# A change to a kernel

A Trainium2 kernel in raw Bass. Each change is traced through the code before it is run; then its result is given, and at the end why.

## The inputs

From the reference program:

~~~python
kernel_name = 'mk_flamingo_gated_d1_seqx_r4_97c036'
~~~

The reference program's inputs, by name, type and shape:

~~~text
x: float32 [2, 1024, 256]
ctx_1024: float32 [2, 77, 256]
mask_BxS2_bk0: bool [2, 77]
g_xattn: float32 [1]
g_ffn: float32 [1]
L0_xattn_Wq: float32 [256, 256]
L0_xattn_bq: float32 [256]
L0_xattn_Wk: float32 [512, 256]
L0_xattn_bk: float32 [512]
L0_xattn_Wfc: float32 [256, 256]
L0_xattn_bfc: float32 [256]
L0_ffn_k0: bool [512, 1024]
L0_ffn_k1: bool [1024, 1024]
L0_ffn_k2: bool [1024, 256]
L0_ffn_s0: float32 []
L0_ffn_s1: float32 []
L0_ffn_s2: float32 []
~~~

## The kernel

This version passes the check below. Lines that stand in the diff are not repeated here, as marked.

~~~python
from contextlib import ExitStack
import numpy as np
import concourse.bass as bass
from concourse import mybir
P = 128
B, S, D, L, H = 2, 1024, 256, 77, 1024
CHUNK = 512
NC = B * S // CHUNK
CB = S // CHUNK
T = CHUNK // P
KD = D // P
KH = H // P
# ... lines 13 to 18 stand in the diff
W1_SCALE = 2.0 ** -10
# ... lines 20 to 29 stand in the diff
    out_rows = out.rearrange("(c p t) d -> p c t d", c=NC, p=P)
    ctx = ExitStack()
    with ctx:
        def sb(name, shape, dt=f32):
            return ctx.enter_context(nc.sbuf_tensor(name, shape, dt))
        def sem(name):
            return ctx.enter_context(nc.semaphore(name))
# ... lines 37 to 43 stand in the diff
        bfc_sb = sb("bfc_sb", [L, D])
        mask_sb = sb("mask_sb", [P, BL], u8)
        scal = sb("scal", [P, 5])
        k0_sb = sb("k0_sb", [P, 2 * KD, H], u8)
# ... lines 48 to 53 stand in the diff
        ident = sb("ident", [P, P])
        ones = sb("ones", [P, P])
        wq_mean = sb("wq_mean", [P, 2, KD])
        wqc = sb("wqc", [P, KD, D])
        bq_wide = sb("bq_wide", [P, KD, P])
        KT = sb("KT", [P, KD, BL])
        VT = sb("VT", [P, KD, BL])
        G = sb("G", [P, KD, NC, L])
        key_bias = sb("key_bias", [P, NC, L])
        V2 = sb("V2", [L, NC, D])
        gates = sb("gates", [P, 2])
        gate_x = sb("gate_x", [P, NC])
        all_masked = sb("all_masked", [P, 4, B])
        signs = sb("signs", [P, 3, 2])
        weight_scale = sb("weight_scale", [P, 5])
# ... lines 69 to 78 stand in the diff
        neg_max = sb("neg_max", [P, T])
# ... lines 80 to 85 stand in the diff
        h1 = [sb(f"h1_{h}", [P, KH, CHUNK], f16) for h in ("hi", "lo")]
        h2 = [sb(f"h2_{h}", [P, KH, CHUNK], f16) for h in ("hi", "lo")]
        hid = [ctx.enter_context(nc.psum_tensor(f"hid{i}", [P, 512], f32)) for i in range(NF)]
        aux = [ctx.enter_context(nc.psum_tensor(f"aux{i}", [P, 512], f32)) for i in range(4)]
        ps_K, ps_V, ps_G, ps_qb = (h[:, 0:BL * n].rearrange("p (a b) -> p a b", a=n)
# ... lines 91 to 98 stand in the diff
        x_in = [sem(f"x_in{c}") for c in range(NC)]
        xT_in = sem("xT_in")
        k0_in, k1_in, k2_in = sem("k0_in"), [sem(f"k1_in{i}") for i in range(2)], sem("k2_in")
        ident_step = sem("ident_step")
        ones_set = sem("ones_set")
# ... lines 104 to 114 stand in the diff
                                                  sem("nT_lo_done"))
        hidden_mm, hi_done, lo_done = sem("hidden_mm"), sem("hi_done"), sem("lo_done")
# ... lines 117 to 133 stand in the diff
            with sp.Fori(0, NC - 1) as c:
                sp.wait_ge(scores_mm, c + 1)
                sp.dma_start(xT_sb[:], xT[:, bass.ds(c + 1, 1)]).then_inc(xT_in, 16)
                sp.wait_ge(rows_done, T * c + T)
                sp.dma_start(out_rows[:, bass.ds(c, 1)], x_sb[:, bass.ds(c, 1)]).then_inc(stored, 16)
            for t in range(T):
                sp.wait_ge(rows_done, T * (NC - 1) + t + 1)
                sp.dma_start(out_rows[:, NC - 1, t], x_sb[:, NC - 1, t]).then_inc(stored, 16)
# ... lines 142 to 153 stand in the diff
                nc.gpsimd.tensor_scalar(W1[:, k], k1_sb[:, k], weight_scale[:, 2:3], weight_scale[:, 3:4],
                                        ALU.mult, ALU.add).then_inc(W1_done, 1)
            pool.wait_ge(k2_in, 16)
# ... lines 157 to 213 stand in the diff
            mlp(NC - 1, False)
# ... lines 215 to 244 stand in the diff
                for t in range(T):
# ... lines 246 to 298 stand in the diff
                    dve.wait_ge(hi_done, HB * c + n + 1)
                    V.scalar_tensor_tensor(lo[:, n % KH], hid[n % NF][:, :], 0.0, hi[:, n % KH],
# ... lines 301 to 317 stand in the diff
            V.scalar_tensor_tensor(signs[:, 1], scal[:, 2:4], 0.0, signs[:, 0],
                                   ALU.is_gt, ALU.subtract).then_inc(setup_step, 1)
            dve.wait_ge(setup_step, 2)
            V.tensor_scalar(weight_scale[:, 0:1], signs[:, 1, 0:1], 2 * W0_SCALE, None, ALU.mult)
            V.tensor_scalar(weight_scale[:, 1:2], signs[:, 1, 0:1], -2 * W0_SCALE, None, ALU.mult)
# ... lines 323 to 339 stand in the diff
            dve.wait_ge(cols_in, 16)
            dve.wait_ge(ones_set, 1)
# ... lines 342 to 383 stand in the diff
        @block.tensor
        def _(pe):
            def query_scores(c):
                pe.wait_ge(xT_in, 16 * c + 16)
                for t in range(T):
                    for k in range(KD):
                        g = G[:, k, c] if isinstance(c, int) else G[:, k, bass.ds(c, 1)]
                        last = nc.tensor.matmul(ps_scores[:, t], xT_sb[:, k, t * P:(t + 1) * P], g,
                                                start=(k == 0), stop=(k == KD - 1))
# ... lines 393 to 454 stand in the diff
            for m in range(KD):
                for k in range(KD):
                    last = nc.tensor.matmul(ps_K[:, m], wkT_sb[:, k, m * P:(m + 1) * P], ctxT_sb[:, k],
                                            start=(k == 0), stop=(k == KD - 1))
            last.then_inc(kv_mm, 1)
            pe.wait_ge(wqc_done, KD)
            pe.wait_ge(KT_done, KD)
            for m in range(KD):
                for k in range(KD):
                    last = nc.tensor.matmul(ps_G[:, m], wqc[:, k, m * P:(m + 1) * P], KT[:, k],
                                            start=(k == 0), stop=(k == KD - 1))
            last.then_inc(kv_mm, 1)
            pe.wait_ge(bq_wide_done, KD)
# ... lines 468 to 481 stand in the diff
                for k in range(KD):
                    last = nc.tensor.matmul(ps_V2[0:L, b * D:(b + 1) * D], VT[:, k, b * L:(b + 1) * L], wfcT_sb[:, k],
                                            start=(k == 0), stop=(k == KD - 1))
            last.then_inc(kv_mm, 1)
            pe.wait_ge(ident_step, 2)
            transpose_probs(0)
# ... lines 488 to 496 stand in the diff
def kernel(**inputs):
    import concourse.bacc as bacc
    from concourse.bass_utils import run_bass_kernel_spmd
    a = {name: np.asarray(v) for name, v in inputs.items()}
    def tiles(m):
        return np.ascontiguousarray(m.reshape(m.shape[0] // P, P, m.shape[1]).transpose(1, 0, 2))
    x = a["x"].reshape(B * S, D)
    arrays = {
# ... lines 505 to 511 stand in the diff
        "bfc": a["L0_xattn_bfc"],
        "mask": a["mask_BxS2_bk0"].reshape(BL),
        "scalars": np.concatenate([a[n].reshape(1) for n in
                                   ("g_xattn", "g_ffn", "L0_ffn_s0", "L0_ffn_s1", "L0_ffn_s2")]),
        "k0": tiles(a["L0_ffn_k0"]),
        "k1": tiles(a["L0_ffn_k1"]),
        "k2": tiles(a["L0_ffn_k2"]),
    }
    arrays = {n: np.ascontiguousarray(v) for n, v in arrays.items()}
    nc = bacc.Bacc("TRN2", target_bir_lowering=False, num_devices=1)
    args = [nc.dram_tensor(n, v.shape, mybir.dt.from_np(v.dtype), kind="ExternalInput").ap()
            for n, v in arrays.items()]
    out = nc.dram_tensor("out", (B * S, D), mybir.dt.float32, kind="ExternalOutput").ap()
    flamingo_kernel(nc, *args, out)
    r = run_bass_kernel_spmd(nc, [arrays], core_ids=[0])
    return r.results[0]["out"].reshape(B, S, D)
~~~

## The check

Each version is built for the chip and then run in the instruction-level simulator with its race detector on. The run must end, and the outputs must be finite and agree with the reference within bounds. A version can fail by a data race, a semaphore race, a deadlock, NaN or inf, wrong values, a read of memory that it has not written, or a refusal by the build. The simulator fills memory that was never written with NaN and refuses most reads of bytes that still belong to an earlier tile.

## Change 1, to the kernel above

~~~diff
--- before.py
+++ after.py
@@ -13,6 +13,8 @@
 BL = B * L
 HB = 2 * KH
 TB = 512 // D
+HALVES = T // TB
+HALF = CHUNK // HALVES
 NF = 4
 N_SCALE = 2.0 ** 10
 W0_SCALE = 2.0 ** -4
@@ -20,10 +22,9 @@
 OUT_SCALE = 4.0 / (N_SCALE * W0_SCALE * W1_SCALE)
 MASKED = -1e30
 EPS = 1e-5
-RSQRT_GUESS = float(0x5F3759DF)
-LN_STEPS = 3 + 3 * 3
-ATTEND_STEPS = 2 * LN_STEPS + 8
-def flamingo_kernel(nc, x, xT, ctxT, wkT, wq, wfcT, bias_cols, bfc, mask, scalars, k0, k1, k2, out):
+RSTD_STEPS = 5
+ATTEND_STEPS = 2 * (2 + RSTD_STEPS) + HALVES + 3
+def flamingo_kernel(nc, x, xT, ctxT, wkT, wvT, wq, wfcT, bias_cols, bfc, mask, scalars, k0, k1, k2, out):
     f32, f16, u8, i32 = mybir.dt.float32, mybir.dt.float16, mybir.dt.uint8, mybir.dt.int32
     ALU, ACT, AX = mybir.AluOpType, mybir.ActivationFunctionType, mybir.AxisListType
     x_rows = x.rearrange("(c p t) d -> p c t d", c=NC, p=P)
@@ -37,7 +38,8 @@
         x_sb = sb("x_sb", [P, NC, T, D])
         xT_sb = sb("xT_sb", [P, KD, CHUNK])
         ctxT_sb = sb("ctxT_sb", [P, KD, BL])
-        wkT_sb = sb("wkT_sb", [P, KD, 2 * D])
+        wkT_sb = sb("wkT_sb", [P, KD, D])
+        wvT_sb = sb("wvT_sb", [P, KD, D])
         wq_sb = sb("wq_sb", [P, KD, D])
         wfcT_sb = sb("wfcT_sb", [P, KD, D])
         cols = sb("cols", [P, 6])
@@ -48,6 +50,7 @@
         k1_sb = sb("k1_sb", [P, KH, H], u8)
         k2_sb = sb("k2_sb", [P, KH, D], u8)
         W0 = sb("W0", [P, KD, H], f16)
+        W0_top = sb("W0_top", [P, KD, H], f16)
         W0_bottom = sb("W0_bottom", [P, KD, H], f16)
         W1 = sb("W1", [P, KH, H], f16)
         W2 = sb("W2", [P, KH, D], f16)
@@ -69,10 +72,10 @@
         out_gate = sb("out_gate", [P, 3])
         stats = sb("stats", [P, T, 6])
         mean_var = sb("mean_var", [P, T, 2])
-        rs_var = sb("rs_var", [P, T])
-        rs_half = sb("rs_half", [P, T], i32)
-        rs_y = sb("rs_y", [P, 4, T])
-        rs_t = sb("rs_t", [P, 2, T])
+        var_eps = sb("var_eps", [P, T])
+        std = sb("std", [P, T])
+        rstd_guess = sb("rstd_guess", [P, T])
+        newton = sb("newton", [P, 2, T])
         wait_bearer = sb("wait_bearer", [P, 1])
         rstd_q = sb("rstd_q", [P, T])
         scores = sb("scores", [P, T, L])
@@ -80,6 +83,7 @@
         probs = sb("probs", [P, T, L])
         prob_sum = sb("prob_sum", [P, T])
         row_scale = sb("row_scale", [P, 2, T])
+        rstd_n = sb("rstd_n", [P, T])
         probsT = sb("probsT", [L, CHUNK])
         xn = sb("xn", [P, T, D])
         nT = [sb(f"nT_{h}", [P, KD, CHUNK], f16) for h in ("hi", "lo")]
@@ -91,8 +95,8 @@
                                    for h, n in zip(hid, (KD, KD, KD, 1)))
         ps_V2 = aux[2]
         ps_scores = aux[0][:, 0:T * L].rearrange("p (t l) -> p t l", t=T)
-        ps_probsT = aux[1]
-        ps_nT = aux[0:2]
+        ps_probsT = [aux[1], aux[0]]
+        ps_nT = [aux[h][:, :].rearrange("p (k n) -> p k n", k=KD) for h in range(HALVES)]
         ps_rows = [aux[2 + t // TB][:, (t % TB) * D:(t % TB + 1) * D] for t in range(T)]
         ctx_in, wk_in, wv_in, wq_in, wfc_in = sem("ctx_in"), sem("wk_in"), sem("wv_in"), sem("wq_in"), sem("wfc_in")
         cols_in, scal_in, mask_in, bfc_in = sem("cols_in"), sem("scal_in"), sem("mask_in"), sem("bfc_in")
@@ -104,11 +108,13 @@
         setup_step = sem("setup_step")
         wqc_done, bq_wide_done = sem("wqc_done"), sem("bq_wide_done")
         kv_mm = sem("kv_mm")
+        key_bias_done = sem("key_bias_done")
         KT_done, VT_done, G_done, V2_done = sem("KT_done"), sem("VT_done"), sem("G_done"), sem("V2_done")
         gates_done, weight_scale_done = sem("gates_done"), sem("weight_scale_done")
-        W0_bottom_done, W0_done, W1_done, W2_done = (sem("W0_bottom_done"), sem("W0_done"),
+        W0_parts_done, W0_done, W1_done, W2_done = (sem("W0_parts_done"), sem("W0_done"),
                                                      sem("W1_done"), sem("W2_done"))
         attend_step = sem("attend_step")
+        std_done = sem("std_done")
         scores_mm, neg_max_done, probs_done = sem("scores_mm"), sem("neg_max_done"), sem("probs_done")
         probsT_mm, probsT_done, values_mm = sem("probsT_mm"), sem("probsT_done"), sem("values_mm")
         xn_done, nT_mm, nT_hi_done, nT_lo_done = (sem("xn_done"), sem("nT_mm"), sem("nT_hi_done"),
@@ -117,17 +123,21 @@
         rows_mm, rows_done = sem("rows_mm"), sem("rows_done")
         stored = sem("stored")
         block = ctx.enter_context(nc.Block())
+        def at(tensor, c):
+            return tensor[:, c] if isinstance(c, int) else tensor[:, bass.ds(c, 1)]
         @block.sync
         def _(sp):
             sp.dma_start(ctxT_sb[:], ctxT).then_inc(ctx_in, 16)
-            sp.dma_start(wkT_sb[:, :, 0:D], wkT[:, :, 0:D]).then_inc(wk_in, 16)
+            sp.dma_start(wkT_sb[:], wkT).then_inc(wk_in, 16)
+            sp.dma_start(wq_sb[:], wq).then_inc(wq_in, 16)
+            sp.dma_start(x_sb[:, 0], x_rows[:, 0]).then_inc(x_in[0], 16)
             sp.dma_start(xT_sb[:], xT[:, 0]).then_inc(xT_in, 16)
-            sp.dma_start(x_sb[:, 0], x_rows[:, 0]).then_inc(x_in[0], 16)
-            sp.dma_start(wkT_sb[:, :, D:2 * D], wkT[:, :, D:2 * D]).then_inc(wv_in, 16)
+            sp.dma_start(wvT_sb[:], wvT).then_inc(wv_in, 16)
             sp.dma_start(wfcT_sb[:], wfcT).then_inc(wfc_in, 16)
+            sp.dma_start(k0_sb[:], k0).then_inc(k0_in, 16)
             for i in range(2):
-                half = slice(i * KH // 2, (i + 1) * KH // 2)
-                sp.dma_start(k1_sb[:, half], k1[:, half]).then_inc(k1_in[i], 16)
+                part = slice(i * KH // 2, (i + 1) * KH // 2)
+                sp.dma_start(k1_sb[:, part], k1[:, part]).then_inc(k1_in[i], 16)
             sp.dma_start(k2_sb[:], k2).then_inc(k2_in, 16)
             for c in range(1, NC):
                 sp.dma_start(x_sb[:, c], x_rows[:, c]).then_inc(x_in[c], 16)
@@ -142,12 +152,18 @@
             sp.wait_ge(stored, 16 * (NC - 1 + T))
         @block.gpsimd
         def _(pool):
+            pool.dma_start(mask_sb[:], mask.partition_broadcast(P)).then_inc(mask_in, 16)
+            pool.dma_start(bfc_sb[:], bfc.partition_broadcast(L)).then_inc(bfc_in, 16)
             nc.gpsimd.memset(ones[:], 1.0).then_inc(ones_set, 1)
             nc.gpsimd.memset(ident[:], 0.0).then_inc(ident_step, 1)
             pool.wait_ge(ident_step, 1)
             nc.gpsimd.affine_select(out=ident[:], in_=ident[:], compare_op=ALU.not_equal, fill=1.0, base=0,
                                     pattern=[[-1, P]], channel_multiplier=1).then_inc(ident_step, 1)
             pool.wait_ge(weight_scale_done, 1)
+            pool.wait_ge(k0_in, 16)
+            for i, part in enumerate((W0_top, W0_bottom)):
+                nc.gpsimd.tensor_scalar(part[:], k0_sb[:, i * KD:(i + 1) * KD], weight_scale[:, i:i + 1], 0.0,
+                                        ALU.mult, ALU.add).then_inc(W0_parts_done, 1)
             for k in range(KH):
                 if k % (KH // 2) == 0:
                     pool.wait_ge(k1_in[k // (KH // 2)], 16)
@@ -157,57 +173,66 @@
             nc.gpsimd.tensor_scalar(W2[:], k2_sb[:], 2.0, -1.0, ALU.mult, ALU.add).then_inc(W2_done, 1)
         @block.scalar
         def _(act):
-            act.dma_start(wq_sb[:], wq).then_inc(wq_in, 16)
             act.dma_start(cols[:], bias_cols).then_inc(cols_in, 16)
             act.dma_start(scal[:], scalars.partition_broadcast(P)).then_inc(scal_in, 16)
-            act.dma_start(mask_sb[:], mask.partition_broadcast(P)).then_inc(mask_in, 16)
-            act.dma_start(bfc_sb[:], bfc.partition_broadcast(L)).then_inc(bfc_in, 16)
-            act.dma_start(k0_sb[:], k0).then_inc(k0_in, 16)
-            act.preload_act_table(ACT.Exp)
+            act.preload_act_table(ACT.Sqrt)
+            def root(c, which):
+                act.wait_ge(attend_step, ATTEND_STEPS * c + (3 if which == 0 else ATTEND_STEPS - RSTD_STEPS + 1))
+                nc.scalar.activation(std[:], var_eps[:], ACT.Sqrt).then_inc(std_done, 1)
             def exponentials(c):
-                act.wait_ge(neg_max_done, c + 1)
-                for t in range(T):
+                for t in range(T):
+                    if t % TB == 0:
+                        act.wait_ge(neg_max_done, HALVES * c + t // TB + 1)
                     nc.scalar.activation(probs[:, t], scores[:, t], ACT.Exp, bias=neg_max[:, t:t + 1], scale=1.0,
                                          accum_out=prob_sum[:, t:t + 1]).then_inc(probs_done, 1)
             def copy_probsT(c):
-                act.wait_ge(probsT_mm, c + 1)
-                nc.scalar.activation(probsT[:], ps_probsT[0:L, :], ACT.Copy).then_inc(probsT_done, 1)
+                for h in range(HALVES):
+                    act.wait_ge(probsT_mm, HALVES * c + h + 1)
+                    nc.scalar.activation(probsT[:, h * HALF:(h + 1) * HALF], ps_probsT[h][0:L, 0:HALF],
+                                         ACT.Copy).then_inc(probsT_done, 1)
             def split_hi(c):
-                for k in range(KD):
-                    act.wait_ge(nT_mm, KD * c + k + 1)
-                    nc.scalar.activation(nT[0][:, k], ps_nT[k][:, :], ACT.Copy, scale=N_SCALE).then_inc(nT_hi_done, 1)
+                for h in range(HALVES):
+                    act.wait_ge(nT_mm, HALVES * c + h + 1)
+                    nc.scalar.activation(nT[0][:, :, h * HALF:(h + 1) * HALF], ps_nT[h], ACT.Copy,
+                                         scale=N_SCALE).then_inc(nT_hi_done, 1)
             def mlp(c, attend_next):
                 for n in range(HB):
                     h = (h1, h2)[n // KH][0]
                     act.wait_ge(hidden_mm, HB * c + n + 1)
                     nc.scalar.activation(h[:, n % KH], hid[n % NF][:, :], ACT.Relu).then_inc(hi_done, 1)
+                    if attend_next and n == 8:
+                        root(c + 1, 0)
+                    if attend_next and n == 9:
+                        exponentials(c + 1)
                     if attend_next and n == 10:
-                        exponentials(c + 1)
-                    if attend_next and n == 11:
                         copy_probsT(c + 1)
+                    if attend_next and n == 12:
+                        root(c + 1, 1)
                     if attend_next and n == 14:
                         split_hi(c + 1)
             act.wait_ge(cols_in, 16)
             act.wait_ge(kv_mm, 1)
             for m in range(KD):
                 nc.scalar.activation(KT[:, m], ps_K[:, m], ACT.Identity, bias=cols[:, m:m + 1]).then_inc(KT_done, 1)
+            def copy_G(c):
+                keys = slice(c // CB * L, (c // CB + 1) * L)
+                nc.scalar.activation(G[:, :, c], ps_G[:, :, keys], ACT.Copy).then_inc(G_done, 1)
+            act.wait_ge(kv_mm, 2)
+            copy_G(0)
+            root(0, 0)
+            act.preload_act_table(ACT.Exp)
             act.wait_ge(scal_in, 16)
             nc.scalar.activation(gates[:], scal[:, 0:2], ACT.Tanh).then_inc(gates_done, 1)
-            act.wait_ge(kv_mm, 2)
-            for b in range(B):
-                for i in range(CB):
-                    nc.scalar.activation(G[:, :, b * CB + i], ps_G[:, :, b * L:(b + 1) * L],
-                                         ACT.Copy).then_inc(G_done, 1)
             act.wait_ge(kv_mm, 4)
             for m in range(KD):
                 nc.scalar.activation(VT[:, m], ps_V[:, m], ACT.Identity,
                                      bias=cols[:, KD + m:KD + m + 1]).then_inc(VT_done, 1)
-            act.wait_ge(k0_in, 16)
-            act.wait_ge(weight_scale_done, 1)
-            nc.scalar.activation(W0_bottom[:], k0_sb[:, KD:2 * KD], ACT.Copy,
-                                 scale=weight_scale[:, 1:2]).then_inc(W0_bottom_done, 1)
             exponentials(0)
+            act.preload_act_table(ACT.Sqrt)
             copy_probsT(0)
+            for c in range(1, NC):
+                copy_G(c)
+            root(0, 1)
             split_hi(0)
             with act.Fori(0, NC - 1) as c:
                 mlp(c, True)
@@ -215,30 +240,23 @@
         @block.vector
         def _(dve):
             V = nc.vector
-            def rsqrt_rows(base, dst):
-                V.tensor_scalar(rs_var[:], mean_var[:, :, 1], EPS, None, ALU.add).then_inc(attend_step, 1)
-                dve.wait_ge(attend_step, base + 1)
-                V.tensor_scalar(rs_half[:], rs_var[:].bitcast(i32), 1, None,
-                                ALU.logical_shift_right).then_inc(attend_step, 1)
+            def row_rstd(c, base, which, dst):
+                V.tensor_scalar(var_eps[:], mean_var[:, :, 1], EPS, None, ALU.add).then_inc(attend_step, 1)
+                dve.wait_ge(std_done, 2 * c + which + 1)
+                V.reciprocal(rstd_guess[:], std[:]).then_inc(attend_step, 1)
                 dve.wait_ge(attend_step, base + 2)
-                V.tensor_scalar(rs_y[:, 0].bitcast(i32), rs_half[:], -1.0, RSQRT_GUESS,
-                                ALU.mult, ALU.add).then_inc(attend_step, 1)
-                for i in range(3):
-                    y = rs_y[:, i]
-                    dve.wait_ge(attend_step, base + 3 * i + 3)
-                    V.tensor_tensor(rs_t[:, 0], y, y, ALU.mult).then_inc(attend_step, 1)
-                    dve.wait_ge(attend_step, base + 3 * i + 4)
-                    V.scalar_tensor_tensor(rs_t[:, 1], rs_t[:, 0], -0.5, rs_var[:],
-                                           ALU.mult, ALU.mult).then_inc(attend_step, 1)
-                    dve.wait_ge(attend_step, base + 3 * i + 5)
-                    V.scalar_tensor_tensor(dst if i == 2 else rs_y[:, i + 1], rs_t[:, 1], 1.5, y,
-                                           ALU.add, ALU.mult).then_inc(attend_step, 1)
-            def rows_of(c, t):
+                V.tensor_tensor(newton[:, 0], rstd_guess[:], rstd_guess[:], ALU.mult).then_inc(attend_step, 1)
+                dve.wait_ge(attend_step, base + 3)
+                V.scalar_tensor_tensor(newton[:, 1], newton[:, 0], -0.5, var_eps[:],
+                                       ALU.mult, ALU.mult).then_inc(attend_step, 1)
+                dve.wait_ge(attend_step, base + 4)
+                V.scalar_tensor_tensor(dst, newton[:, 1], 1.5, rstd_guess[:],
+                                       ALU.add, ALU.mult).then_inc(attend_step, 1)
+            def tile(c, t):
                 return x_sb[:, c, t] if isinstance(c, int) else x_sb[:, bass.ds(c, 1), t]
-            def query_rstd(c):
-                base = ATTEND_STEPS * c
-                for t in range(T):
-                    last = V.bn_stats(stats[:, t], rows_of(c, t))
+            def statistics(c, base):
+                for t in range(T):
+                    last = V.bn_stats(stats[:, t], tile(c, t))
                 last.then_inc(attend_step, 1)
                 dve.wait_ge(attend_step, base + 1)
                 V.tensor_copy(wait_bearer[:], scal[:, 0:1])
@@ -246,53 +264,54 @@
                     last = V.bn_aggr(mean_var[:, t], stats[:, t])
                 last.then_inc(attend_step, 1)
                 dve.wait_ge(attend_step, base + 2)
-                rsqrt_rows(base + 2, rstd_q[:])
+            def query_rstd(c):
+                base = ATTEND_STEPS * c
+                statistics(c, base)
+                row_rstd(c, base + 2, 0, rstd_q[:])
             def softmax_max(c):
-                base = ATTEND_STEPS * c + 2 + LN_STEPS
+                base = ATTEND_STEPS * c + 2 + RSTD_STEPS
                 dve.wait_ge(attend_step, base)
                 dve.wait_ge(scores_mm, c + 1)
-                bias = key_bias[:, c] if isinstance(c, int) else key_bias[:, bass.ds(c, 1)]
-                for t in range(T):
-                    last = V.scalar_tensor_tensor(scores[:, t], ps_scores[:, t], rstd_q[:, t:t + 1], bias,
-                                                  ALU.mult, ALU.add)
-                last.then_inc(attend_step, 1)
-                dve.wait_ge(attend_step, base + 1)
-                V.reduce_max(neg_max[:], scores[:], AX.X, negate=True).then_inc(neg_max_done, 1)
+                for h in range(HALVES):
+                    tiles = range(h * TB, (h + 1) * TB)
+                    for t in tiles:
+                        last = V.scalar_tensor_tensor(scores[:, t], ps_scores[:, t], rstd_q[:, t:t + 1],
+                                                      at(key_bias, c), ALU.mult, ALU.add)
+                    last.then_inc(attend_step, 1)
+                    dve.wait_ge(attend_step, base + h + 1)
+                    V.reduce_max(neg_max[:, tiles[0]:tiles[-1] + 1], scores[:, tiles[0]:tiles[-1] + 1], AX.X,
+                                 negate=True).then_inc(neg_max_done, 1)
             def residual_and_norm(c):
-                base = ATTEND_STEPS * c + 3 + LN_STEPS
+                base = ATTEND_STEPS * c + 2 + RSTD_STEPS + HALVES
                 dve.wait_ge(probs_done, T * c + T)
                 V.reciprocal(row_scale[:, 0], prob_sum[:]).then_inc(attend_step, 1)
                 dve.wait_ge(attend_step, base + 1)
-                gate = gate_x[:, c:c + 1] if isinstance(c, int) else gate_x[:, bass.ds(c, 1)]
-                V.tensor_scalar(row_scale[:, 1], row_scale[:, 0], gate, None, ALU.mult).then_inc(attend_step, 1)
+                V.tensor_scalar(row_scale[:, 1], row_scale[:, 0], gate_x[:, bass.ds(c, 1)], None,
+                                ALU.mult).then_inc(attend_step, 1)
                 dve.wait_ge(attend_step, base + 2)
                 for t in range(T):
                     if t % TB == 0:
-                        dve.wait_ge(values_mm, T // TB * c + t // TB + 1)
-                    last = V.scalar_tensor_tensor(rows_of(c, t), ps_rows[t], row_scale[:, 1, t:t + 1], rows_of(c, t),
+                        dve.wait_ge(values_mm, HALVES * c + t // TB + 1)
+                    last = V.scalar_tensor_tensor(tile(c, t), ps_rows[t], row_scale[:, 1, t:t + 1], tile(c, t),
                                                   ALU.mult, ALU.add)
                 last.then_inc(attend_step, 1)
                 dve.wait_ge(attend_step, base + 3)
                 V.tensor_copy(wait_bearer[:], scal[:, 0:1])
-                for t in range(T):
-                    last = V.bn_stats(stats[:, t], rows_of(c, t))
-                last.then_inc(attend_step, 1)
-                dve.wait_ge(attend_step, base + 4)
-                V.tensor_copy(wait_bearer[:], scal[:, 0:1])
-                for t in range(T):
-                    last = V.bn_aggr(mean_var[:, t], stats[:, t])
-                last.then_inc(attend_step, 1)
-                dve.wait_ge(attend_step, base + 5)
-                rsqrt_rows(base + 5, row_scale[:, 0])
-                dve.wait_ge(attend_step, base + 5 + LN_STEPS)
-                for t in range(T):
-                    V.tensor_scalar(xn[:, t], rows_of(c, t), mean_var[:, t, 0:1], row_scale[:, 0, t:t + 1],
+                statistics(c, base + 3)
+                row_rstd(c, base + 5, 1, rstd_n[:])
+                dve.wait_ge(attend_step, base + 5 + RSTD_STEPS)
+                for t in range(T):
+                    V.tensor_scalar(xn[:, t], tile(c, t), mean_var[:, t, 0:1], rstd_n[:, t:t + 1],
                                     ALU.subtract, ALU.mult).then_inc(xn_done, 1)
             def split_lo(c):
-                for k in range(KD):
-                    dve.wait_ge(nT_hi_done, KD * c + k + 1)
-                    V.scalar_tensor_tensor(nT[1][:, k], ps_nT[k][:, :], N_SCALE, nT[0][:, k],
+                for h in range(HALVES):
+                    cols_h = slice(h * HALF, (h + 1) * HALF)
+                    dve.wait_ge(nT_hi_done, HALVES * c + h + 1)
+                    V.scalar_tensor_tensor(nT[1][:, :, cols_h], ps_nT[h], N_SCALE, nT[0][:, :, cols_h],
                                            ALU.mult, ALU.subtract).then_inc(nT_lo_done, 1)
+            def output_rows(c, t, rows):
+                V.scalar_tensor_tensor(tile(c, t), rows, out_gate[:, 2:3], tile(c, t),
+                                       ALU.mult, ALU.add).then_inc(rows_done, 1)
             def mlp(c, attend_next):
                 for n in range(HB):
                     hi, lo = (h1, h2)[n // KH]
@@ -301,17 +320,19 @@
                                            ALU.max, ALU.subtract).then_inc(lo_done, 1)
                     if attend_next and n == 8:
                         query_rstd(c + 1)
-                    if attend_next and n == 9:
                         softmax_max(c + 1)
-                    if attend_next and n == 12:
+                    if attend_next and n == 11:
                         residual_and_norm(c + 1)
                     if attend_next and n == 14:
                         split_lo(c + 1)
                 for t in range(T):
-                    if t % TB == 0:
-                        dve.wait_ge(rows_mm, T // TB * c + t // TB + 1)
-                    V.scalar_tensor_tensor(rows_of(c, t), ps_rows[t], out_gate[:, 2:3], rows_of(c, t),
-                                           ALU.mult, ALU.add).then_inc(rows_done, 1)
+                    if attend_next:
+                        if t % TB == 0:
+                            dve.wait_ge(rows_mm, HALVES * c + t // TB + 1)
+                        output_rows(c, t, ps_rows[t])
+                    else:
+                        dve.wait_ge(rows_mm, HALVES * (NC - 1) + t + 1)
+                        output_rows(c, t, hid[t][:, 0:D])
             dve.wait_ge(scal_in, 16)
             V.tensor_scalar(signs[:, 0], scal[:, 2:4], 0.0, None, ALU.is_lt).then_inc(setup_step, 1)
             dve.wait_ge(setup_step, 1)
@@ -323,17 +344,11 @@
             V.tensor_scalar(weight_scale[:, 2:3], signs[:, 1, 1:2], 2 * W1_SCALE, None, ALU.mult)
             V.tensor_scalar(weight_scale[:, 3:4], signs[:, 1, 1:2], -W1_SCALE, None,
                             ALU.mult).then_inc(weight_scale_done, 1)
-            V.tensor_tensor(signs[:, 2], signs[:, 1], scal[:, 2:4], ALU.mult).then_inc(setup_step, 1)
-            dve.wait_ge(setup_step, 3)
-            V.scalar_tensor_tensor(out_gate[:, 0:1], signs[:, 2, 0:1], OUT_SCALE, signs[:, 2, 1:2],
-                                   ALU.mult, ALU.mult).then_inc(setup_step, 1)
-            dve.wait_ge(setup_step, 4)
-            V.tensor_tensor(out_gate[:, 1:2], out_gate[:, 0:1], scal[:, 4:5], ALU.mult).then_inc(setup_step, 1)
             dve.wait_ge(wq_in, 16)
             V.reduce_sum(wq_mean[:, 0], wq_sb[:], AX.X).then_inc(setup_step, 1)
-            dve.wait_ge(setup_step, 6)
+            dve.wait_ge(setup_step, 3)
             V.tensor_scalar(wq_mean[:, 1], wq_mean[:, 0], -1.0 / D, None, ALU.mult).then_inc(setup_step, 1)
-            dve.wait_ge(setup_step, 7)
+            dve.wait_ge(setup_step, 4)
             for k in range(KD):
                 V.tensor_scalar(wqc[:, k], wq_sb[:, k], wq_mean[:, 1, k:k + 1], None,
                                 ALU.add).then_inc(wqc_done, 1)
@@ -342,42 +357,51 @@
             for k in range(KD):
                 V.tensor_scalar(bq_wide[:, k], ones[:], cols[:, 2 * KD + k:2 * KD + k + 1], None,
                                 ALU.mult).then_inc(bq_wide_done, 1)
+            dve.wait_ge(x_in[0], 16)
+            query_rstd(0)
+            def add_mask(c):
+                keys = slice(c // CB * L, (c // CB + 1) * L)
+                V.scalar_tensor_tensor(key_bias[:, c], mask_sb[:, keys], MASKED, ps_qb[:, 0, keys],
+                                       ALU.mult, ALU.add).then_inc(key_bias_done, 1)
             dve.wait_ge(mask_in, 16)
+            dve.wait_ge(kv_mm, 3)
+            add_mask(0)
+            dve.wait_ge(key_bias_done, 1)
+            softmax_max(0)
+            for c in range(1, NC):
+                add_mask(c)
+            V.tensor_tensor(signs[:, 2], signs[:, 1], scal[:, 2:4], ALU.mult).then_inc(setup_step, 1)
             V.tensor_reduce(all_masked[:, 0], mask_sb[:].rearrange("p (b l) -> p b l", b=B), AX.X,
                             ALU.min).then_inc(setup_step, 1)
+            dve.wait_ge(setup_step, 6)
+            V.scalar_tensor_tensor(out_gate[:, 0:1], signs[:, 2, 0:1], OUT_SCALE, signs[:, 2, 1:2],
+                                   ALU.mult, ALU.mult).then_inc(setup_step, 1)
+            V.tensor_scalar(all_masked[:, 1], all_masked[:, 0], -1.0, 1.0, ALU.mult, ALU.add).then_inc(setup_step, 1)
             dve.wait_ge(setup_step, 8)
-            V.tensor_scalar(all_masked[:, 1], all_masked[:, 0], -1.0, 1.0, ALU.mult, ALU.add).then_inc(setup_step, 1)
-            dve.wait_ge(setup_step, 9)
+            V.tensor_tensor(out_gate[:, 1:2], out_gate[:, 0:1], scal[:, 4:5], ALU.mult).then_inc(setup_step, 1)
             V.reciprocal(all_masked[:, 2], all_masked[:, 1]).then_inc(setup_step, 1)
             dve.wait_ge(setup_step, 10)
             V.tensor_tensor(all_masked[:, 3], all_masked[:, 2], all_masked[:, 2], ALU.subtract).then_inc(setup_step, 1)
+            dve.wait_ge(gates_done, 1)
+            V.tensor_tensor(out_gate[:, 2:3], out_gate[:, 1:2], gates[:, 1:2], ALU.mult)
             dve.wait_ge(setup_step, 11)
-            dve.wait_ge(gates_done, 1)
             for c in range(NC):
-                V.tensor_tensor(gate_x[:, c:c + 1], all_masked[:, 3, c // CB:c // CB + 1], gates[:, 0:1], ALU.add)
-            V.tensor_tensor(out_gate[:, 2:3], out_gate[:, 1:2], gates[:, 1:2], ALU.mult).then_inc(setup_step, 1)
-            dve.wait_ge(x_in[0], 16)
-            query_rstd(0)
-            dve.wait_ge(kv_mm, 3)
-            for c in range(NC):
-                keys = slice(c // CB * L, (c // CB + 1) * L)
-                last = V.scalar_tensor_tensor(key_bias[:, c], mask_sb[:, keys], MASKED, ps_qb[:, 0, keys],
-                                              ALU.mult, ALU.add)
+                last = V.tensor_tensor(gate_x[:, c:c + 1], all_masked[:, 3, c // CB:c // CB + 1], gates[:, 0:1],
+                                       ALU.add)
             last.then_inc(setup_step, 1)
-            dve.wait_ge(setup_step, 13)
-            softmax_max(0)
             dve.wait_ge(bfc_in, 16)
             dve.wait_ge(kv_mm, 5)
             for c in range(NC):
                 V.tensor_tensor(V2[:, c], ps_V2[0:L, c // CB * D:(c // CB + 1) * D], bfc_sb[:],
                                 ALU.add).then_inc(V2_done, 1)
-            dve.wait_ge(W0_bottom_done, 1)
-            V.scalar_tensor_tensor(W0[:], k0_sb[:, 0:KD], weight_scale[:, 0:1], W0_bottom[:],
-                                   ALU.mult, ALU.add).then_inc(W0_done, 1)
+            dve.wait_ge(W0_parts_done, 2)
+            V.tensor_tensor(W0[:], W0_top[:], W0_bottom[:], ALU.add).then_inc(W0_done, 1)
+            dve.wait_ge(setup_step, 12)
             residual_and_norm(0)
             split_lo(0)
             for c in range(1, NC):
                 dve.wait_ge(x_in[c], 16)
+            dve.wait_ge(key_bias_done, NC)
             with dve.Fori(0, NC - 1) as c:
                 mlp(c, True)
             mlp(NC - 1, False)
@@ -393,62 +417,66 @@
                 last.then_inc(scores_mm, 1)
             def transpose_probs(c):
                 for t in range(T):
+                    h, i = t // TB, t % TB
                     pe.wait_ge(probs_done, T * c + t + 1)
-                    last = nc.tensor.transpose(ps_probsT[0:L, t * P:(t + 1) * P], probs[:, t], ident[:])
-                last.then_inc(probsT_mm, 1)
+                    last = nc.tensor.transpose(ps_probsT[h][0:L, i * P:(i + 1) * P], probs[:, t], ident[:])
+                    if i == TB - 1:
+                        last.then_inc(probsT_mm, 1)
             def attend_values(c):
-                pe.wait_ge(probsT_done, c + 1)
-                v2 = V2[:, c] if isinstance(c, int) else V2[:, bass.ds(c, 1)]
-                for t in range(T):
-                    last = nc.tensor.matmul(ps_rows[t][:, :], probsT[:, t * P:(t + 1) * P], v2,
+                for t in range(T):
+                    if t % TB == 0:
+                        pe.wait_ge(probsT_done, HALVES * c + t // TB + 1)
+                    last = nc.tensor.matmul(ps_rows[t][:, :], probsT[:, t * P:(t + 1) * P], at(V2, c),
                                             start=True, stop=True)
                     if t % TB == TB - 1:
                         last.then_inc(values_mm, 1)
             def transpose_xn(c):
-                pe.wait_ge(xn_done, T * c + T)
-                for k in range(KD):
-                    for t in range(T):
-                        last = nc.tensor.transpose(ps_nT[k][:, t * P:(t + 1) * P], xn[:, t, k * P:(k + 1) * P],
-                                                   ident[:])
+                for h in range(HALVES):
+                    pe.wait_ge(xn_done, T * c + TB * (h + 1))
+                    for k in range(KD):
+                        for i in range(TB):
+                            last = nc.tensor.transpose(ps_nT[h][:, k, i * P:(i + 1) * P],
+                                                       xn[:, h * TB + i, k * P:(k + 1) * P], ident[:])
                     last.then_inc(nT_mm, 1)
             def mlp(c, attend_next):
-                pe.wait_ge(nT_lo_done, KD * c + KD)
                 for m in range(KH):
                     if m >= NF:
                         pe.wait_ge(lo_done, HB * c + m - NF + 1)
-                    for k in range(KD):
-                        for half in range(2):
-                            last = nc.tensor.matmul(hid[m % NF][:, :], W0[:, k, m * P:(m + 1) * P], nT[half][:, k],
-                                                    start=(k == 0 and half == 0), stop=(k == KD - 1 and half == 1))
+                    for part, ready in enumerate((nT_hi_done, nT_lo_done)):
+                        if m == 0:
+                            pe.wait_ge(ready, HALVES * c + HALVES)
+                        for k in range(KD):
+                            last = nc.tensor.matmul(hid[m % NF][:, :], W0[:, k, m * P:(m + 1) * P], nT[part][:, k],
+                                                    start=(k == 0 and part == 0), stop=(k == KD - 1 and part == 1))
                     last.then_inc(hidden_mm, 1)
+                pe.wait_ge(W1_done, KH)
                 for m in range(KH):
                     if attend_next and m == 1:
                         query_scores(c + 1)
+                    if attend_next and m == 3:
+                        transpose_probs(c + 1)
                     if attend_next and m == 4:
-                        transpose_probs(c + 1)
-                    if attend_next and m == 5:
                         attend_values(c + 1)
                     if attend_next and m == 7:
                         transpose_xn(c + 1)
-                    if m > 0:
-                        pe.wait_ge(lo_done, HB * c + KH + m - NF + 1)
-                    for k in range(KH):
-                        if m == 0:
-                            pe.wait_ge(lo_done, HB * c + max(k + 1, KH - NF + 1))
-                        if isinstance(c, int) and c == 0 and m == 0:
-                            pe.wait_ge(W1_done, k + 1)
-                        for half in range(2):
-                            last = nc.tensor.matmul(hid[m % NF][:, :], W1[:, k, m * P:(m + 1) * P], h1[half][:, k],
-                                                    start=(k == 0 and half == 0), stop=(k == KH - 1 and half == 1))
+                    pe.wait_ge(lo_done, HB * c + KH + m - NF + 1)
+                    for part, ready in enumerate((hi_done, lo_done)):
+                        for k in range(KH):
+                            if m == 0:
+                                pe.wait_ge(ready, HB * c + k + 1)
+                            last = nc.tensor.matmul(hid[m % NF][:, :], W1[:, k, m * P:(m + 1) * P], h1[part][:, k],
+                                                    start=(k == 0 and part == 0), stop=(k == KH - 1 and part == 1))
                     last.then_inc(hidden_mm, 1)
-                for t in range(T):
-                    for k in range(KH):
-                        if t == 0:
-                            pe.wait_ge(lo_done, HB * c + KH + k + 1)
-                        for half in range(2):
-                            last = nc.tensor.matmul(ps_rows[t][:, :], h2[half][:, k, t * P:(t + 1) * P], W2[:, k],
-                                                    start=(k == 0 and half == 0), stop=(k == KH - 1 and half == 1))
-                    if t % TB == TB - 1:
+                pe.wait_ge(W2_done, 1)
+                for t in range(T):
+                    rows = ps_rows[t] if attend_next else hid[t][:, 0:D]
+                    for part, ready in enumerate((hi_done, lo_done)):
+                        for k in range(KH):
+                            if t == 0:
+                                pe.wait_ge(ready, HB * c + KH + k + 1)
+                            last = nc.tensor.matmul(rows, h2[part][:, k, t * P:(t + 1) * P], W2[:, k],
+                                                    start=(k == 0 and part == 0), stop=(k == KH - 1 and part == 1))
+                    if not attend_next or t % TB == TB - 1:
                         last.then_inc(rows_mm, 1)
             pe.wait_ge(ctx_in, 16)
             pe.wait_ge(wk_in, 16)
@@ -468,14 +496,14 @@
             for k in range(KD):
                 last = nc.tensor.matmul(ps_qb[:, 0], bq_wide[:, k], KT[:, k], start=(k == 0), stop=(k == KD - 1))
             last.then_inc(kv_mm, 1)
+            pe.wait_ge(G_done, 1)
+            query_scores(0)
             pe.wait_ge(wv_in, 16)
             for m in range(KD):
                 for k in range(KD):
-                    last = nc.tensor.matmul(ps_V[:, m], wkT_sb[:, k, D + m * P:D + (m + 1) * P], ctxT_sb[:, k],
+                    last = nc.tensor.matmul(ps_V[:, m], wvT_sb[:, k, m * P:(m + 1) * P], ctxT_sb[:, k],
                                             start=(k == 0), stop=(k == KD - 1))
             last.then_inc(kv_mm, 1)
-            pe.wait_ge(G_done, NC)
-            query_scores(0)
             pe.wait_ge(wfc_in, 16)
             pe.wait_ge(VT_done, KD)
             for b in range(B):
@@ -488,9 +516,8 @@
             pe.wait_ge(V2_done, NC)
             attend_values(0)
             transpose_xn(0)
+            pe.wait_ge(G_done, NC)
             pe.wait_ge(W0_done, 1)
-            pe.wait_ge(W1_done, KH)
-            pe.wait_ge(W2_done, 1)
             with pe.Fori(0, NC - 1) as c:
                 mlp(c, True)
             mlp(NC - 1, False)
@@ -505,7 +532,8 @@
         "x": x,
         "xT": x.reshape(NC, P, T, KD, P).transpose(4, 0, 3, 2, 1).reshape(P, NC, KD, CHUNK),
         "ctxT": tiles(a["ctx_1024"].reshape(BL, D).T),
-        "wkT": tiles(a["L0_xattn_Wk"].T),
+        "wkT": tiles(a["L0_xattn_Wk"][:D].T),
+        "wvT": tiles(a["L0_xattn_Wk"][D:].T),
         "wq": tiles(a["L0_xattn_Wq"]),
         "wfcT": tiles(a["L0_xattn_Wfc"].T),
         "bias_cols": np.concatenate([a["L0_xattn_bk"].reshape(-1, P).T, a["L0_xattn_bq"].reshape(-1, P).T], 1),
~~~

### Trace

1. The hunks in order.
 - Constants: HALVES = 2, HALF = 256, RSTD_STEPS = 5, ATTEND_STEPS = 2*7+2+3 = 19; new argument `wvT`.
 - Buffers: `wkT_sb` is split into `wkT_sb` and `wvT_sb`; new `W0_top`, `var_eps`, `std`, `rstd_guess`, `newton`, `rstd_n`.
 - PSUM: `ps_probsT = [aux[1], aux[0]]`; `ps_nT` by halves on aux0/aux1.
 - Semaphores: `key_bias_done`, `std_done`, `W0_parts_done`.
 - Sync and gpsimd queues: DMAs reordered and moved; gpsimd builds the two W0 parts.
 - ScalarE: `root` (Sqrt), halves in `exponentials`, `copy_probsT` and `split_hi`, `copy_G` per chunk, table preloads.
 - VectorE: Newton rstd, softmax by halves, setup reordered, the last chunk's rows read from `hid[t]`.
 - TensorE: hi part before lo part, moved insertion points, last-chunk rows written to `hid[t][:, 0:D]`, relocated W1/W2/G waits.
 - Host: `wkT` and `wvT` arrays.

2. Does 19 match the increments on `attend_step`? `statistics` gives 2, `row_rstd` gives 5 (var_eps, reciprocal, newton0, newton1, dst), softmax 2, residual 3, `statistics` 2, `row_rstd` 5: total 19. `root` waits for +3 (2+1) and for 19-5+1 = 15 (14 steps, then var_eps). `residual_and_norm` ends at base+10 with base = 19c+9, which is 19(c+1). The constants agree.

3. Are `var_eps` and `std` reused safely? VectorE waits on `std_done` 2c+which+1 before `reciprocal`, so Sqrt has read `var_eps` before its next write. ScalarE's next `std` write waits on an `attend_step` later than the reciprocal's increment. Newton operands each have a wait (base+2, +3, +4), as the Trainium skill's VectorE page requires for a same-engine read after write. Closed.

4. Setup order: signs0 and signs1 give 1 and 2, the wq sum 3, its scale 4, signs2 5, all_masked0 6, out_gate0 and all_masked1 7 and 8, out_gate1 and all_masked2 9 and 10, all_masked3 11, gate_x 12. Waits 3, 4, 6, 8, 10, 11, 12 each cover the operand read next. `out_gate[:, 2:3]` carries no increment but precedes the gate_x increment on the same engine.

5. W0 parts: gpsimd waits on `weight_scale_done` and `k0_in` 16, reads SBUF only, and writes `W0_top` and `W0_bottom`; VectorE adds them after `W0_parts_done` 2. Columns 0 and 1 of `weight_scale` are the two factors used before. No PSUM operand reaches gpsimd.

6. First pass deadlock? ScalarE: KT, `copy_G(0)` after kv_mm 2, `root(0, 0)` needs `attend_step` 3. VectorE reaches that after wqc, bq_wide and `x_in[0]`, all independent of the root. TensorE: kv_mm 3, G_done 1, `query_scores(0)`, then ps_V. VectorE needs scores_mm 1, and ScalarE gets kv_mm 4. V2 follows VT_done, then transposes, values and residual; `root(0, 1)` comes after `copy_probsT(0)`. No cycle.

7. Loop pass deadlock, c = 0: hidden_mm 9 comes from layer-two m=0. ScalarE n=8 runs `root(1, 0)` after VectorE n=8 starts `query_rstd(1)`. `query_scores(1)` stands before m=1 and waits on xT only. Exponentials at n=9 need hidden_mm 10, which is m=1. Transposes before m=3 need those probs; values before m=4 need `copy_probsT` at n=10, which needs m=2. Residual at n=11 needs m=3; `root(1, 1)` at n=12 needs m=4, which waits lo_done 9. `transpose_xn` before m=7 needs xn from n=11. Everything moves forward.

8. Aux banks: the second half of probs is transposed into aux0, where `ps_scores` lies. Probs t=2 needs neg_max_done 2c+2, raised after both halves of scores are read, so aux0 is free. `transpose_xn` then overwrites aux0 and aux1 after `probsT_done` 2c+2, so ScalarE's copies are finished. `query_scores` of the next chunk follows the nT_lo wait. While ScalarE reads one half TensorE writes the other bank. Closed.

9. TensorE m=0 now starts on `nT_hi_done` before `nT_lo_done`. hid0 in the next chunk was last read at lo n=15 or earlier; the preceding rows stage waited lo_done up to 16(c+1). For chunk 0, hid0 was ps_K, guarded by KT_done; hid1 by VT_done, hid2 by `G_done` NC, and hid3 (ps_qb) by nT_lo at m=0, since `split_lo` follows `add_mask` on VectorE. Closed.

10. Layer two: `pe.wait_ge(lo_done, HB * c + KH + m - NF + 1)` gives 5 at m=0, which is lo n=4, hid0's previous tile; 9 at m=4; 12 at m=7, which is lo n=11 in hid3. Each bank is released before reuse. m=0 waits hi then lo per k for h1.

11. Last-chunk rows (c = 3): `rows = ps_rows[t] if attend_next else hid[t][:, 0:D]`. For t=0 this is hid0. Its prior contents are layer-two m=4, that is n=12, since 12 % 4 = 0. Its readers are ScalarE's `nc.scalar.activation(h[:, n % KH], hid[n % NF][:, :], ACT.Relu)` (raising hi_done to 48+13 = 61) and VectorE's `V.scalar_tensor_tensor(lo[:, n % KH], hid[n % NF][:, :], ...)` (raising lo_done to 61). What has TensorE waited for when it issues the first row matmul?

12. The lines before it: m=7 waited lo_done 48+8+7-4+1 = 60, which is n=11. `pe.wait_ge(W2_done, 1)` comes from gpsimd and was met long before. At t=0, part 0, k=0, the wait is hi_done 48+8+1 = 57. So the first matmul, with start set, writes hid0[:, 0:256] knowing only lo_done 60. lo n=12 needs 61. With attend_next False no `transpose_xn` wait stands between. The wait that would cover it, lo_done 61, comes at part 1, k=4, after nine or more writes into hid0.

13. Could hi_done cover it? The k=4 wait of part 0 is hi_done 61, covering ScalarE's read alone, after k=0..3 have been written. VectorE's read of hid0 remains uncovered throughout part 0. The Trainium skill's PSUM page says TensorE writing a bank that ScalarE or VectorE reads on the same quadrants is a collision the hardware does not arbitrate. In time the sixteen m=7 matmuls probably leave the reads finished, but no semaphore says so. This is an unordered write against a read.

14. Remaining rows: t=1, 2, 3 write hid1 to hid3 after t=0 has waited lo_done 64, so they are ordered. VectorE reads `hid[t][:, 0:D]` after rows_mm 2*3+t+1, matching 6 earlier increments plus one per t. For attend_next True the rows go to aux2/aux3, whose residual reads precede xn_done.

15. Weighing: counts, progress and values hold, and the setup operands are written before use. The one fault is the row matmul of the last chunk into hid0, unordered against the reads of n=12 on every run of that code. Timing probably leaves values intact, so the forecast is that the race detector reports a data race on hid0.

Verdict before the run: it fails with a data race (chance of passing: 7 in 100).

### Result

The version failed with a data race.

~~~text
PsumBankConflict: PSUM bank conflict (core 0): PE WRITE(hid0) and the earlier Activation READ(hid0) both use PSUM bank 0, partitions 0-31, and nothing orders them: the earlier instruction is Activation instruction #112 and engine PE is only synchronized with Activation instructions through #111.
Prior Instruction I-301 : ACT Activation wait:S[hidden_mm]>=61 out=[dt.float16@h2_hi_set+2048:[[4096, 128], [1, 512]]] in=[dt.float32@hid0_set:[[512, 128], [1, 512]], 0, 1, 0] func=ActivationFunctionType.Relu  update:S[hi_done]++1
Current Instruction I-1392 :  PE Matmult wait:S[hi_done]>=57 out=[dt.float32@hid0_set:[[512, 128], [1, 256]]] in=[dt.float16@W2_set:[[2048, 128], [1, 256]], dt.float16@h2_hi_set:[[4096, 128], [1, 128]]] start_tensor_calc=True stop_tensor_calc=False tile_size=(128, 128) tile_position=(0, 0) 
~~~

## Trying a fix

Steps 11 to 13 found it: I-301, waiting for `hidden_mm` 61, is ScalarE's n=12 Relu on hid0, and I-1392, waiting for `hi_done` 57, is the first row matmul. A repair must make TensorE wait for `lo_done` 61, which also covers the Relu.

~~~diff
--- before.py
+++ after.py
@@ -469,4 +469,6 @@
                     last.then_inc(hidden_mm, 1)
                 pe.wait_ge(W2_done, 1)
+                if not attend_next:
+                    pe.wait_ge(lo_done, HB * c + HB - NF + 1)
                 for t in range(T):
                     rows = ps_rows[t] if attend_next else hid[t][:, 0:D]
~~~

For c = 3 the new count is 48 + 16 - 4 + 1 = 61. VectorE raises it after reading hid0 for n=12, and that read itself waits for `hi_done` 61, so both readers are covered. It depends only on m=4 of layer two, already issued, so no deadlock arises. Rows t=1 to 3 follow `lo_done` 64. The remaining risk is a second fault that the first one hid. Chance of passing: 88 in 100.

The patched version passed the check.

The run confirms the added wait in the simulator; the patched version was not run on a chip. It cures the fault. With it, the first `hi` row matmuls of the last chunk can no longer start before VectorE's n = 12 has finished. "A repair must make TensorE wait for `lo_done` 61" is too strong: t = 0 could instead use `ps_rows[0]` in both the matmuls and `output_rows`.

## Why change 1 failed

The deciding rule, from the message and the Trainium skill's PSUM page, is that accesses by two engines to one bank and quadrant must be ordered. The page says a chip raises `PSUM_COLLISION` on overlap. Whether these accesses overlap in time was not run.

In the earlier kernel every chunk's rows went to `ps_rows` in aux2 and aux3, which no layer-two tile uses.

The trace in hindsight. The forecast of the trace was right, and steps 11 and 12 decided it. The remarks in steps 13 and 15 that the reads "probably" finish in time are guesses; the result shows missing order, not timing.

The patched version, whose only edit is this wait, passed. For the simulator that agrees with the step counts of step 2 and the progress traced in steps 6 and 7. VectorE's uncovered read in step 13 is real in the code but not named by the message.

To carry over. When a change sends an output to a PSUM bank that was a rotating work buffer, find the last tile in that bank and check that the writer's waits before its first write cover every engine's read of that tile, directly or through another engine's waits.
